# Rescheduling of next-superblock preparation and gather pacing in the GAT edge loop

A Trainium2 kernel in raw Bass, reviewed for correctness before it was run.

## The reference

~~~python
import numpy as np
import jax
import jax.numpy as jnp
def _softmax(x, axis=-1):
    return jax.nn.softmax(x, axis=axis)
def _gelu(x):
    return jax.nn.gelu(x, approximate=True)
def _silu(x):
    return jax.nn.silu(x)
def _sigmoid(x):
    return jax.nn.sigmoid(x)
def _layernorm(x, axis=-1, eps=1e-05):
    m = jnp.mean(x, axis=axis, keepdims=True)
    v = jnp.var(x, axis=axis, keepdims=True)
    return (x - m) / jnp.sqrt(v + eps)
def _scatter_add(tgt, idx, src, axis=0):
    return tgt.at[idx].add(src)
def _segment_sum(src, seg, n):
    return jax.ops.segment_sum(src, seg, n)
kernel_name = 'mk_gnn_preln_d2_gnn_r8_1206c7'
def setup_inputs(seed: int=0):
    np.random.seed(seed)
    _w = jnp.asarray
    def _rec_inputs():
        import jax
        import jax.numpy as jnp
        _gk = jax.random.key(seed)
        x = -0.0003713 + 1 * jax.random.normal(jax.random.fold_in(_gk, 1), (12500, 256), jnp.float32)
        src = jax.random.randint(jax.random.fold_in(_gk, 2), (200000,), 0, 12500, jnp.int32)
        dst = jax.random.randint(jax.random.fold_in(_gk, 3), (200000,), 0, 12500, jnp.int32)
        _o = jnp.argsort(dst, stable=True)
        src = src[_o]
        dst = dst[_o]
        edge_attr_16 = -0.000153872 + 1.00011 * jax.random.normal(jax.random.fold_in(_gk, 12), (200000, 16), jnp.float32)
        edge_attr_4 = 0.0007022 + 0.999661 * jax.random.normal(jax.random.fold_in(_gk, 13), (200000, 4), jnp.float32)
        return (x, src, dst, edge_attr_16, edge_attr_4)
    x, src, dst, edge_attr_16, edge_attr_4 = _rec_inputs()
    def _L0_gnn_setup():
        import jax, jax.numpy as jnp
        import numpy as np
        N, E, C, R, HID = (6250, 62500, 64, 16, 64)
        key = jax.random.key(seed)
        ks = jax.random.split(key, 24)
        g = lambda k, shape, s=1.0: jax.random.normal(k, shape, dtype=jnp.float32) * s
        cs = C ** (-0.5)
        inp = {'h': g(ks[0], (N, 4 * C)), 'edge_index': jax.random.randint(ks[1], (2, E), 0, N), 'edge_sh': g(ks[2], (E, 4)), 'edge_rbf': g(ks[3], (E, R)), 'W_up0': g(ks[4], (C, C), cs), 'W_up1': g(ks[5], (C, C), cs), 'M1': g(ks[6], (R, HID), R ** (-0.5)), 'M2': g(ks[7], (HID, HID), HID ** (-0.5)), 'M3': g(ks[8], (HID, HID), HID ** (-0.5)), 'M4': g(ks[9], (HID, 4 * C), HID ** (-0.5)), 'W_lin0': g(ks[10], (C, C), cs), 'W_lin1': g(ks[11], (C, C), cs), 'Wsc0': g(ks[12], (C, C), cs), 'Wsc1': g(ks[13], (C, C), cs), 'Wc0': g(ks[14], (C, 5)), 'Wc1': g(ks[15], (C, 4)), 'WB0': g(ks[16], (C, C), cs), 'WB1': g(ks[17], (C, C), cs), 'gamma0': jnp.ones((C,), jnp.float32), 'beta0': jnp.zeros((C,), jnp.float32), 'gamma1': jnp.ones((C,), jnp.float32)}
        return inp
    _L0_gnn_all = _L0_gnn_setup()
    _L0_gnn_in = {k: v for k, v in _L0_gnn_all.items() if k in ('W_up0', 'W_up1', 'M1', 'M2', 'M3', 'M4', 'W_lin0', 'W_lin1', 'Wsc0', 'Wsc1', 'Wc0', 'Wc1', 'WB0', 'WB1', 'gamma0', 'beta0', 'gamma1')}
    del _L0_gnn_all
    def _L1_gnn_setup():
        import jax, jax.numpy as jnp
        import numpy as np
        N_NODES = 6250
        N_EDGES = 100000
        IN_FEATS = 256
        OUT_FEATS = 64
        HEADS = 4
        NEG_SLOPE = 0.2
        W_SCALE = 0.05
        def gat_layer(h, src, dst, W, al, ar, b):
            H, F = al.shape
            n = h.shape[0]
            feat = (h @ W).reshape(n, H, F)
            el = jnp.sum(feat * al[None], axis=-1)
            er = jnp.sum(feat * ar[None], axis=-1)
            e = jax.nn.leaky_relu(el[src] + er[dst], NEG_SLOPE)
            m = jax.ops.segment_max(e, dst, num_segments=n)
            ex = jnp.exp(e - m[dst])
            denom = jax.ops.segment_sum(ex, dst, num_segments=n)
            a = ex / denom[dst]
            msg = feat[src] * a[:, :, None]
            out = jax.ops.segment_sum(msg, dst, num_segments=n)
            out = out + b.reshape(1, H, F)
            out = jax.nn.elu(out)
            return out.reshape(n, H * F)
        key = jax.random.key(seed)
        ks = jax.random.split(key, 12)
        h = jax.random.normal(ks[0], (N_NODES, IN_FEATS), dtype=jnp.float32)
        src = jax.random.randint(ks[1], (N_EDGES,), 0, N_NODES, dtype=jnp.int32)
        dst = jax.random.randint(ks[2], (N_EDGES,), 0, N_NODES, dtype=jnp.int32)
        W1 = jax.random.normal(ks[3], (IN_FEATS, HEADS * OUT_FEATS), dtype=jnp.float32) * W_SCALE
        al1 = jax.random.normal(ks[4], (HEADS, OUT_FEATS), dtype=jnp.float32) * W_SCALE
        ar1 = jax.random.normal(ks[5], (HEADS, OUT_FEATS), dtype=jnp.float32) * W_SCALE
        b1 = jnp.zeros((HEADS * OUT_FEATS,), dtype=jnp.float32)
        W2 = jax.random.normal(ks[6], (HEADS * OUT_FEATS, HEADS * OUT_FEATS), dtype=jnp.float32) * W_SCALE
        al2 = jax.random.normal(ks[7], (HEADS, OUT_FEATS), dtype=jnp.float32) * W_SCALE
        ar2 = jax.random.normal(ks[8], (HEADS, OUT_FEATS), dtype=jnp.float32) * W_SCALE
        b2 = jnp.zeros((HEADS * OUT_FEATS,), dtype=jnp.float32)
        return {'h': h, 'src': src, 'dst': dst, 'W1': W1, 'al1': al1, 'ar1': ar1, 'b1': b1, 'W2': W2, 'al2': al2, 'ar2': ar2, 'b2': b2}
    _L1_gnn_all = _L1_gnn_setup()
    _L1_gnn_in = {k: v for k, v in _L1_gnn_all.items() if k in ('W1', 'al1', 'ar1', 'b1', 'W2', 'al2', 'ar2', 'b2')}
    del _L1_gnn_all
    return {'x': x, 'src': src, 'dst': dst, 'edge_attr_16': edge_attr_16, 'edge_attr_4': edge_attr_4, 'L0_gnn_W_up0': _L0_gnn_in['W_up0'], 'L0_gnn_W_up1': _L0_gnn_in['W_up1'], 'L0_gnn_M1': _L0_gnn_in['M1'], 'L0_gnn_M2': _L0_gnn_in['M2'], 'L0_gnn_M3': _L0_gnn_in['M3'], 'L0_gnn_M4': _L0_gnn_in['M4'], 'L0_gnn_W_lin0': _L0_gnn_in['W_lin0'], 'L0_gnn_W_lin1': _L0_gnn_in['W_lin1'], 'L0_gnn_Wsc0': _L0_gnn_in['Wsc0'], 'L0_gnn_Wsc1': _L0_gnn_in['Wsc1'], 'L0_gnn_Wc0': _L0_gnn_in['Wc0'], 'L0_gnn_Wc1': _L0_gnn_in['Wc1'], 'L0_gnn_WB0': _L0_gnn_in['WB0'], 'L0_gnn_WB1': _L0_gnn_in['WB1'], 'L0_gnn_gamma0': _L0_gnn_in['gamma0'], 'L0_gnn_beta0': _L0_gnn_in['beta0'], 'L0_gnn_gamma1': _L0_gnn_in['gamma1'], 'L1_gnn_W1': _L1_gnn_in['W1'], 'L1_gnn_al1': _L1_gnn_in['al1'], 'L1_gnn_ar1': _L1_gnn_in['ar1'], 'L1_gnn_b1': _L1_gnn_in['b1'], 'L1_gnn_W2': _L1_gnn_in['W2'], 'L1_gnn_al2': _L1_gnn_in['al2'], 'L1_gnn_ar2': _L1_gnn_in['ar2'], 'L1_gnn_b2': _L1_gnn_in['b2']}
def reference(x, src, dst, edge_attr_16, edge_attr_4, L0_gnn_W_up0, L0_gnn_W_up1, L0_gnn_M1, L0_gnn_M2, L0_gnn_M3, L0_gnn_M4, L0_gnn_W_lin0, L0_gnn_W_lin1, L0_gnn_Wsc0, L0_gnn_Wsc1, L0_gnn_Wc0, L0_gnn_Wc1, L0_gnn_WB0, L0_gnn_WB1, L0_gnn_gamma0, L0_gnn_beta0, L0_gnn_gamma1, L1_gnn_W1, L1_gnn_al1, L1_gnn_ar1, L1_gnn_b1, L1_gnn_W2, L1_gnn_al2, L1_gnn_ar2, L1_gnn_b2):
    import jax
    import jax.numpy as jnp
    def _L0_gnn_ref(h, edge_index, edge_sh, edge_rbf, W_up0, W_up1, M1, M2, M3, M4, W_lin0, W_lin1, Wsc0, Wsc1, Wc0, Wc1, WB0, WB1, gamma0, beta0, gamma1):
        import jax, jax.numpy as jnp
        import numpy as np
        N, E, C, R, HID = (6250, 62500, 64, 16, 64)
        n = h.shape[0]
        h0 = h[:, :C]
        h1 = h[:, C:].reshape(n, C, 3)
        up0 = h0 @ W_up0
        up1 = jnp.einsum('ncx,cd->ndx', h1, W_up1)
        r = jax.nn.silu(edge_rbf @ M1)
        r = jax.nn.silu(r @ M2)
        r = jax.nn.silu(r @ M3)
        tpw = (r @ M4).reshape(-1, 4, C)
        snd, rcv = (edge_index[0], edge_index[1])
        x0 = up0[snd]
        x1 = up1[snd]
        sh0 = edge_sh[:, 0]
        sh1 = edge_sh[:, 1:]
        inv3 = 1.0 / jnp.sqrt(jnp.float32(3.0))
        m0e = tpw[:, 0] * x0 * sh0[:, None] + tpw[:, 3] * jnp.einsum('ecx,ex->ec', x1, sh1) * inv3
        m1e = tpw[:, 1][:, :, None] * x0[:, :, None] * sh1[:, None, :] + tpw[:, 2][:, :, None] * x1 * sh0[:, None, None]
        msg0 = jax.ops.segment_sum(m0e, rcv, num_segments=n)
        msg1 = jax.ops.segment_sum(m1e, rcv, num_segments=n)
        A0 = msg0 @ W_lin0
        A1 = jnp.einsum('ncx,cd->ndx', msg1, W_lin1)
        sc0 = h0 @ Wsc0
        sc1 = jnp.einsum('ncx,cd->ndx', h1, Wsc1)
        vv = jnp.sum(A1 * A1, -1)
        B0 = Wc0[:, 0] * A0 + Wc0[:, 1] * A0 * A0 + Wc0[:, 2] * vv + Wc0[:, 3] * A0 ** 3 + Wc0[:, 4] * A0 * vv
        B1 = (Wc1[:, 0] + Wc1[:, 1] * A0 + Wc1[:, 2] * A0 * A0 + Wc1[:, 3] * vv)[..., None] * A1
        o0 = B0 @ WB0 + sc0
        o1 = jnp.einsum('ncx,cd->ndx', B1, WB1) + sc1
        eps = jnp.float32(1e-05)
        mu = jnp.mean(o0, 0)
        xc = o0 - mu
        var = jnp.mean(xc * xc, 0)
        n0 = xc * jax.lax.rsqrt(var + eps) * gamma0 + beta0
        nrm1 = jnp.mean(jnp.sum(o1 * o1, -1) / 3.0, 0)
        n1 = o1 * (jax.lax.rsqrt(nrm1 + eps) * gamma1)[None, :, None]
        return jnp.concatenate([n0, n1.reshape(n, 3 * C)], -1)
    def _L1_gnn_ref(h, src, dst, W1, al1, ar1, b1, W2, al2, ar2, b2):
        import jax, jax.numpy as jnp
        import numpy as np
        N_NODES = 6250
        N_EDGES = 100000
        IN_FEATS = 256
        OUT_FEATS = 64
        HEADS = 4
        NEG_SLOPE = 0.2
        W_SCALE = 0.05
        def gat_layer(h, src, dst, W, al, ar, b):
            H, F = al.shape
            n = h.shape[0]
            feat = (h @ W).reshape(n, H, F)
            el = jnp.sum(feat * al[None], axis=-1)
            er = jnp.sum(feat * ar[None], axis=-1)
            e = jax.nn.leaky_relu(el[src] + er[dst], NEG_SLOPE)
            m = jax.ops.segment_max(e, dst, num_segments=n)
            ex = jnp.exp(e - m[dst])
            denom = jax.ops.segment_sum(ex, dst, num_segments=n)
            a = ex / denom[dst]
            msg = feat[src] * a[:, :, None]
            out = jax.ops.segment_sum(msg, dst, num_segments=n)
            out = out + b.reshape(1, H, F)
            out = jax.nn.elu(out)
            return out.reshape(n, H * F)
        h = gat_layer(h, src, dst, W1, al1, ar1, b1)
        h = gat_layer(h, src, dst, W2, al2, ar2, b2)
        return h
    edge_index = jnp.stack([src, dst])
    h = jnp.maximum(_layernorm(x, axis=-1), 0.0)
    x = x + _L0_gnn_ref(h, edge_index, edge_attr_4, edge_attr_16, L0_gnn_W_up0, L0_gnn_W_up1, L0_gnn_M1, L0_gnn_M2, L0_gnn_M3, L0_gnn_M4, L0_gnn_W_lin0, L0_gnn_W_lin1, L0_gnn_Wsc0, L0_gnn_Wsc1, L0_gnn_Wc0, L0_gnn_Wc1, L0_gnn_WB0, L0_gnn_WB1, L0_gnn_gamma0, L0_gnn_beta0, L0_gnn_gamma1)
    h = jnp.maximum(_layernorm(x, axis=-1), 0.0)
    x = x + _L1_gnn_ref(h, src, dst, L1_gnn_W1, L1_gnn_al1, L1_gnn_ar1, L1_gnn_b1, L1_gnn_W2, L1_gnn_al2, L1_gnn_ar2, L1_gnn_b2)
    return x
_drawn_inputs = setup_inputs
def setup_inputs(seed=0):
    import zlib
    import numpy as np
    out = dict(_drawn_inputs(seed))
    spreads = {'L0_gnn_gamma0': (1.0, 0.2),
     'L0_gnn_beta0': (0.0, 0.1),
     'L0_gnn_gamma1': (1.0, 0.2),
     'L1_gnn_b1': (0.0, 0.1),
     'L1_gnn_b2': (0.0, 0.1)}
    factors = {'L1_gnn_al1': 8.0, 'L1_gnn_ar1': 60.555, 'L1_gnn_al2': 64.0, 'L1_gnn_ar2': 196.394}
    for name, (base, spread) in spreads.items():
        noise = np.random.default_rng([zlib.crc32(name.encode()), seed]).standard_normal(out[name].shape)
        drawn = base * np.exp(spread * noise) if base else spread * noise
        out[name] = jnp.asarray(drawn.astype(out[name].dtype))
    for name, factor in factors.items():
        out[name] = (out[name] * factor).astype(out[name].dtype)
    return out
~~~

## The kernel before

This version passed the check below.

Parts that the change does not touch are left out, as marked.

~~~python
from contextlib import ExitStack
import numpy as np
import concourse.bass as bass
from concourse import mybir
F32, I32, BF16 = mybir.dt.float32, mybir.dt.int32, mybir.dt.bfloat16
ALU, ACT = mybir.AluOpType, mybir.ActivationFunctionType
X = mybir.AxisListType.X
P = 128
N, E, C, H, HID, R = 12500, 200000, 64, 4, 64, 16
D = 4 * C
NT = -(-N // P)
NP_ = NT * P
NPAIR = NT // 2
NQUAD = -(-NT // 4)
VALID = N - (NT - 1) * P
HALF = 4 * P
SBT = 32
SB = -(-E // (SBT * P))
T = SB * SBT
EP = T * P
TG = 14
TP = T // TG
CH = EP // P
GR = D + 2 * H
FR = D + H
SPARE = 4
BIG = 1.0e30
SKIP = float(1 << 22)
EPS = 1e-5
assert NT % 2 == 0 and T == TG * TP and EP == P * CH and T % 8 == 0 and SB % 2 == 1
class Signal:
    def __init__(self, sem, per=1, inc=1, ahead=0):
# ... lines 33 to 53 left out
def program(nc, a, out):
# ... lines 55 to 57 left out
    with top:
# ... lines 59 to 62 left out
        def sb(ctx, name, shape, dt=F32):
            return ctx.enter_context(nc.sbuf_tensor(unique(name), shape, dt))
        def pb(ctx, name, shape, dt=F32):
            return ctx.enter_context(nc.psum_tensor(unique(name), shape, dt))
        def sem(name):
            q.sems.append(nc.alloc_semaphore(name=unique(name)))
            return q.sems[-1]
        def dram(name, shape, dt=F32):
            return nc.dram_tensor(name, shape, dt, kind="Internal").ap()
# ... lines 72 to 270 left out
def layer0_nodes(nc, q):
    a, sb, pb = q.a, q.sb, q.pb
    B = 3
# ... lines 274 to 442 left out
def layer0_edges(nc, q):
    a, sb, pb = q.a, q.sb, q.pb
    B = 4
    K = 2 * B
    with ExitStack() as c:
# ... lines 448 to 470 left out
        s_ix = [Signal(q.sem(f"ix{g}"), inc=16) for g in range(B)]
        s_g = [Signal(q.sem(f"g{g}"), per=8, inc=16) for g in range(B)]
        s_mm = Signal(q.sem("mm"), per=6)
        s_si = Signal(q.sem("si"), per=6)
# ... lines 475 to 493 left out
        with nc.Block() as block:
            @block.sync
            def _(eng):
# ... lines 497 to 502 left out
                def harmonics(i, g):
                    eng.dma_start(sh[:, g, :, :].rearrange("p t k -> p (t k)"), a["sh"][i * B + g, :, :]).then_inc(s_sh[g].sem, 16)
                def body(i, last):
                    for k in range(1, K + 1):
                        eng.wait_ge(s_ev.sem, s_ev.at(i, k - 1))
                        eng.nop(nofuse=True)
                        eng.dma_start(out_v[i * K + (k - 1), :, :, :], ost[:, (k - 1) % 4, :, :]).then_inc(s_st[(k - 1) % 4].sem, 16)
                        if k in (4, 8) and not last:
                            eng.wait_ge(s_mm.sem, s_mm.at(i, radial[k]))
                            eng.nop(nofuse=True)
                            features(i + 2, k // 4 - 1)
                        if k % 2 == 1 and not last:
                            eng.wait_ge(s_g[group(k)].sem, s_g[group(k)].at(i))
                            eng.nop(nofuse=True)
                            rows(i + 1, group(k))
                        if k % 2 == 0 and not last:
                            eng.wait_ge(s_msg.sem, s_msg.at(i, k))
                            eng.nop(nofuse=True)
# ... lines 521 to 546 left out
            def _(eng):
                def body(i, last):
                    for g in range(B):
                        eng.wait_ge(s_ix[g].sem, s_ix[g].at(i))
                        eng.wait_ge(s_msg.sem, s_msg.at(i, 2 * g + 2, back=1))
                        eng.nop(nofuse=True)
                        for j in range(8):
                            eng.indirect_dma_start(out=gb[:, g, j, :, :].rearrange("p a c -> p (a c)"), out_offset=None,
                                                   in_=q.table0[:, :],
                                                   in_offset=bass.IndirectOffsetOnAxis(ap=ix[:, g, j:j + 1], axis=0)).then_inc(s_g[g].sem, 16)
                over(eng, body)
            @block.tensor
            def _(eng):
# ... lines 560 to 590 left out
                first_layer(1)
                def body(i, last):
                    for k in range(1, K + 1):
                        if not (last and k == K):
                            eng.wait_ge(s_msg.sem, s_msg.at(i, k - 1))
                            if k in (4, 8):
# ... lines 597 to 599 left out
                        sums(i, k - 1)
                        if k in radial and not (last and k > 2):
                            eng.wait_ge(s_si.sem, s_si.at(i, radial[k] - 1))
                            if k in (4, 8):
# ... lines 604 to 613 left out
            def _(eng):
# ... lines 615 to 647 left out
                choose(0, 1)
                def body(i, last):
                    for k in range(1, K + 1):
                        if not (last and k == K):
                            squares(i, k + 1)
                            if k % 2 == 0:
# ... lines 654 to 656 left out
                        evac(i, k - 1)
                        if k in radial and not (last and k > 2):
                            eng.wait_ge(s_mm.sem, s_mm.at(i, radial[k]))
                            silu({0: r[0][:, :, :], 1: r[1][:, :, :], 2: r3[:, 1 - pair(k), :, :]}[k % 4])
# ... lines 661 to 663 left out
            def _(eng):
# ... lines 665 to 671 left out
                eng.tensor_scalar(m4[:, 3 * C:D], m4[:, 3 * C:D], float(np.float32(1.0) / np.sqrt(np.float32(3.0))), None, ALU.mult).then_inc(s_m4, 1)
                def body(i, last):
                    n = 0
                    def own(ins):
# ... lines 676 to 679 left out
                    for k in range(1, K + 1):
# ... lines 681 to 686 left out
                        if k % 2 == 1:
                            eng.wait_ge(s_g[g].sem, s_g[g].at(i))
                            eng.wait_ge(s_sh[g].sem, s_sh[g].at(i))
                        eng.wait_ge(dv.sem, dv.at(i, n))
# ... lines 691 to 709 left out
def stitch(nc, q, sums, cw, name):
# ... lines 711 to 713 left out
    CK = T // 4
# ... lines 715 to 871 left out
def layer0_update(nc, q):
    a, sb, pb = q.a, q.sb, q.pb
    RB = 3
    with ExitStack() as c:
# ... lines 876 to 901 left out
        with nc.Block() as block:
            @block.sync
            def _(eng):
# ... lines 905 to 922 left out
                for g in range(NQUAD):
                    if g > 0 and g + RB - 1 < NQUAD:
                        eng.wait_ge(s_pO, g)
                        load(g + RB - 1)
# ... lines 927 to 1085 left out
def layer0_norm_and_gat_nodes(nc, q):
    a, sb, pb = q.a, q.sb, q.pb
    B = 3
# ... lines 1089 to 1246 left out
def gat_output(nc, q, n):
    a, sb, pb = q.a, q.sb, q.pb
    B = 3
    with ExitStack() as c:
# ... lines 1251 to 1275 left out
        with nc.Block() as block:
# ... lines 1277 to 1300 left out
            def _(eng):
# ... lines 1302 to 1314 left out
                for g in range(NQUAD):
                    if g + 2 < NQUAD:
                        gather(g + 2)
                    if n == 1 and g > 0:
                        scatter(g - 1)
                if n == 1:
# ... lines 1321 to 1324 left out
            def _(eng):
# ... lines 1326 to 1328 left out
                def scaled(g):
# ... lines 1330 to 1337 left out
                    eng.wait_ge(dv.sem, k)
                    if n == 1 and g >= B:
                        eng.wait_ge(s_pZ, g - B + 1)
                    if n == 2 and g >= B:
                        eng.wait_ge(s_out[g % B], 16 * times(g - B, B))
                    k = dv.up(eng.tensor_tensor(o[:, 0:m, :].rearrange("p t (h c) -> p t h c", c=C), r[:, 0:m, 0:D].rearrange("p t (h c) -> p t h c", c=C),
                                                bc(rd[:, 0:m, :], 3, [P, m, H, C]), ALU.mult))
                    eng.wait_ge(dv.sem, k)
                    k = dv.up(eng.tensor_tensor(o[:, 0:m, :], o[:, 0:m, :], bc(bias[:, :], 1, [P, m, D]), ALU.add))
                    eng.wait_ge(dv.sem, k)
                    eng.tensor_scalar(e[:, 0:m, :], o[:, 0:m, :], 0.0, None, ALU.min).then_inc(s_v, 1)
                def elu(g):
                    m, o, e = size(g), v[g % B], ex[g % B]
                    eng.wait_ge(s_ex, g + 1)
                    if n == 1:
                        eng.scalar_tensor_tensor(o[:, 0:m, :], e[:, 0:m, :], -1.0, o[:, 0:m, :], ALU.add, ALU.max).then_inc(s_u, 1)
                    else:
                        k = dv.up(eng.scalar_tensor_tensor(o[:, 0:m, :], e[:, 0:m, :], -1.0, o[:, 0:m, :], ALU.add, ALU.max))
                        eng.wait_ge(s_x1[g % B], 16 * times(g, B))
                        eng.wait_ge(dv.sem, k)
                        eng.tensor_tensor(o[:, 0:m, 0:C], o[:, 0:m, 0:C], x1[g % B][:, 0:m, 0:C], ALU.add)
                        u = o[:, 0:m, C:D].rearrange("p t (c x) -> p t c x", x=3)
                        eng.tensor_tensor(u, u, x1[g % B][:, 0:m, C:D].rearrange("p t (x c) -> p t c x", c=C), ALU.add).then_inc(s_u, 1)
                if n == 1:
                    eng.wait_ge(s_w, 48)
                    for k in range(2):
                        m = dv.up(eng.tensor_tensor(wt[:, :, :], we[:, :, 0:D], bc(alr[:, k, :], 1, [P, 2, D]), ALU.mult))
                        eng.wait_ge(dv.sem, m)
                        eng.tensor_reduce(we[:, :, D + k * H:D + (k + 1) * H],
                                          wt[:, :, :].rearrange("p j (h c) -> p j h c", c=C), X, ALU.add).then_inc(s_we, 1)
                        eng.wait_ge(s_we, k + 1)
                scaled(0)
                for g in range(NQUAD):
                    if g + 1 < NQUAD:
                        scaled(g + 1)
                    elu(g)
            @block.scalar
            def _(eng):
                def exps(g):
                    eng.wait_ge(s_v, g + 1)
                    eng.activation(ex[g % B][:, 0:size(g), :], ex[g % B][:, 0:size(g), :], ACT.Exp).then_inc(s_ex, 1)
                def across(g):
                    m = size(g) * P
                    eng.wait_ge(s_pZ, g + 1)
                    if g > 1:
                        eng.wait_ge(s_pF, g - 1)
                    eng.activation(hT[g % 2][:, :, 0:m], pZ[g % 2][:, :, 0:m], ACT.Copy).then_inc(s_h, 1)
                def results(g):
                    eng.wait_ge(s_pF, g + 1)
                    if g > 1:
                        eng.wait_ge(s_tab[g % 2], 32 * times(g - 2, 2))
                        eng.wait_ge(s_sc[g % 2], moved(g - 2, 2))
                    eng.activation(f[g % 2][:, 0:size(g), :], pF[:, 0:size(g), 0:GR], ACT.Copy).then_inc(s_f, 1)
                for g in range(NQUAD + 2):
                    if g < NQUAD:
                        exps(g)
                    if n == 1 and 0 < g <= NQUAD:
                        across(g - 1)
                    if n == 1 and g > 1:
                        results(g - 2)
            if n == 1:
                @block.tensor
                def _(eng):
                    def turned(g):
                        eng.wait_ge(s_u, g + 1)
                        if g > 1:
                            eng.wait_ge(s_h, g - 1)
                        for i in range(size(g)):
                            for j in range(2):
                                ins = eng.transpose(pZ[g % 2][:, j, i * P:(i + 1) * P], v[g % B][:, i, j * P:(j + 1) * P], q.ident[:, :])
                        ins.then_inc(s_pZ, 1)
                    def features(g):
                        eng.wait_ge(s_h, g + 1)
                        if g > 0:
                            eng.wait_ge(s_f, g)
                        for i in range(size(g)):
                            for j in range(2):
                                ins = eng.matmul(pF[:, i, 0:GR], hT[g % 2][:, j, i * P:(i + 1) * P], we[:, j, :], start=j == 0, stop=j == 1)
                        ins.then_inc(s_pF, 1)
                    eng.wait_ge(s_we, 2)
                    for g in range(NQUAD + 1):
                        if g < NQUAD:
                            turned(g)
                        if g > 0:
                            features(g - 1)
def gat_edges(nc, q, n):
    a, sb, pb = q.a, q.sb, q.pb
    NQ = SBT // 4
    W, DEN, MAX, EL = range(4)
    with ExitStack() as c:
        held = sb(c, "held", [P, 2, CH])
        ini = sb(c, "ini", [P, H])
        er = sb(c, f"er_g{n}", [P, SB, P])
        ix = sb(c, f"ix_g{n}", [P, 2, SBT], I32)
        gb = sb(c, f"gb_g{n}", [P, 2, SBT, FR])
        ch = gb[:, 1, :, :].rearrange("p t f -> p (t f)")[:, 0:CH * H]
        elc = sb(c, f"elc{n}", [P, H, SBT])
        fs, mm_, ee, ww, dn = (sb(c, f"{x}{n}", [P, P]) for x in ("fs", "mm_", "ee", "ww", "dn"))
        dm = sb(c, f"dm_g{n}", [P, 2, SBT, 2 * H])
        sel = sb(c, f"sel_g{n}", [P, 4, 4, P])
        ost = sb(c, f"ost_g{n}", [P, 4, 4, GR])
        pI = pb(c, f"pI{n}", [P, 4, P])
        pW = [pb(c, f"pW{k}_{n}", [P, 4, P]) for k in range(2)]
        po = [pb(c, f"po{k}_{n}", [P, 2, D]) for k in range(4)]
        nm = lambda x: f"{x}_g{n}"
        s_ini, s_ch, s_held, s_io, s_er = (q.sem(nm(x)) for x in ("ini", "ch", "held", "io", "er"))
        s_out = [q.sem(nm(f"out{k}")) for k in range(2)]
        s_ix = [Signal(q.sem(nm(f"ix{p}")), inc=16) for p in range(2)]
        s_g = [Signal(q.sem(nm(f"g{p}")), per=SBT, inc=16) for p in range(2)]
        s_elc = Signal(q.sem(nm("elc")))
        s_elT = Signal(q.sem(nm("elT")))
        s_d = Signal(q.sem(nm("d")))
        s_w = Signal(q.sem(nm("w")))
        s_den = Signal(q.sem(nm("den")))
        s_wT = Signal(q.sem(nm("wT")))
        s_we = Signal(q.sem(nm("we")))
        s_msg = Signal(q.sem(nm("msg")), per=NQ)
        s_sum = Signal(q.sem(nm("sum")), per=2 * NQ, ahead=2)
        s_ev = Signal(q.sem(nm("ev")), per=2 * NQ, ahead=1)
        s_st = [Signal(q.sem(nm(f"st{p}")), per=NQ // 4, inc=16, ahead=1) for p in range(4)]
        dv = Signal(q.sem(nm("dv")), per=6)
        out_v = q.sums1.rearrange("(b j p) c -> b p j c", j=4, p=P)
        def over(eng, body, first):
            first()
            with eng.Fori(0, SB // 2) as i:
                for p in range(2):
                    body(i * 2 + p, i, p, False)
            body(SB - 1, SB // 2, 0, True)
        assert SB % 2 == 1 and NQ == 8
        with nc.Block() as block:
            @block.sync
            def _(eng):
                def indices(s, p):
                    eng.dma_start(ix[:, p, :].rearrange("p (g j) -> p g j", j=8),
                                  a["src_cols"].rearrange("(s g) p j -> s p g j", g=4)[s, :, :, :]).then_inc(s_ix[p].sem, 16)
                def body(s, i, p, last):
                    if not last:
                        eng.wait_ge(s_g[p].sem, s_g[p].at(i))
                        eng.nop(nofuse=True)
                        indices(i * 2 + (p + 2), p)
                    for k in range(1, NQ + 1):
                        eng.wait_ge(s_ev.sem, s_ev.at(s, 2 * k))
                        eng.nop(nofuse=True)
                        eng.dma_start(out_v[s * NQ + (k - 1), :, :, :], ost[:, k % 4, :, :]).then_inc(s_st[k % 4].sem, 16)
                def first():
                    for s in s_st:
                        eng.sem_inc(s.sem, s.base)
                    indices(0, 0)
                    indices(1, 1)
                    eng.dma_start(ch, q.er_start.rearrange("(p e) h -> p (e h)", p=P)).then_inc(s_ch, 16)
                    for h in range(H):
                        eng.wait_ge(s_held, h + 1)
                        eng.dma_start(q.er_edge.rearrange("h (p e) -> h p e", p=P)[h, :, :], held[:, h % 2, :]).then_inc(s_out[h % 2], 16)
                    for s in s_out:
                        eng.wait_ge(s, 8 * H)
                    view = q.er_edge.rearrange("h (s t e) -> h t s e", t=SBT, e=P)
                    for h in range(H):
                        eng.dma_start(er[h * SBT:(h + 1) * SBT, :, :], view[h, :, :, :]).then_inc(s_er, 16)
                over(eng, body, first)
                eng.wait_ge(s_ix[1].sem, s_ix[1].at(SB // 2))
                for s in s_st:
                    eng.wait_ge(s.sem, s.at(SB - 1))
            @block.gpsimd
            def _(eng):
                def first():
                    eng.indirect_dma_start(out=ini[:, :], out_offset=None, in_=q.er_d, in_offset=col(q.chunk_node, 0)).then_inc(s_ini, 16)
                def body(s, i, p, last):
                    if p == 1:
                        eng.wait_ge(s_held, H)
                    eng.wait_ge(s_ix[p].sem, s_ix[p].at(i))
                    for k in range(1, NQ + 1):
                        eng.wait_ge(s_sum.sem, s_sum.at(s, 2 * k, back=2))
                        eng.nop(nofuse=True)
                        for j in range(4 * k - 4, 4 * k):
                            eng.indirect_dma_start(out=gb[:, p, j, :], out_offset=None, in_=q.table1[:, :],
                                                   in_offset=bass.IndirectOffsetOnAxis(ap=ix[:, p, j:j + 1], axis=0)).then_inc(s_g[p].sem, 16)
                over(eng, body, first)
            @block.tensor
            def _(eng):
                def el_rows(s, p):
                    eng.wait_ge(s_elc.sem, s_elc.at(s))
                    eng.transpose(pW[p][:, EL, :], elc[:, :, :].rearrange("p h t -> p (h t)"), q.ident[:, :]).then_inc(s_elT.sem, 1)
                def weights_back(s, p):
                    eng.wait_ge(s_w.sem, s_w.at(s))
                    eng.wait_ge(s_den.sem, s_den.at(s))
                    eng.transpose(pW[p][:, W, :], ww[:, :], q.ident[:, :])
                    eng.transpose(pW[p][:, MAX, :], mm_[:, :], q.ident[:, :])
                    eng.transpose(pW[p][:, DEN, :], dn[:, :], q.ident[:, :]).then_inc(s_wT.sem, 1)
                def first():
                    eng.sem_inc(s_sum.sem, s_sum.base)
                    el_rows(0, 0)
                    weights_back(0, 0)
                def body(s, i, p, last):
                    for k in range(1, NQ + 1):
                        eng.wait_ge(s_msg.sem, s_msg.at(s, k))
                        for x in range(2):
                            eng.wait_ge(s_ev.sem, s_ev.at(s, 2 * k + x - 5))
                            for j in range(2):
                                tl = 4 * (k - 1) + 2 * x + j
                                ins = eng.matmul(po[2 * (k % 2) + x][:, j, :], sel[:, k % 4, 2 * x + j, :], gb[:, p, tl, 0:D], start=True, stop=True)
                            ins.then_inc(s_sum.sem, 1)
                        if k == NQ - 3 and not last:
                            el_rows(s + 1, 1 - p)
                        if k == NQ - 1 and not last:
                            weights_back(s + 1, 1 - p)
                over(eng, body, first)
            @block.scalar
            def _(eng):
                def el_side_by_side(s, i, p):
                    eng.wait_ge(s_g[p].sem, s_g[p].at(i))
                    eng.activation(elc[:, :, :], gb[:, p, :, D:FR].rearrange("p t h -> p h t"), ACT.Copy).then_inc(s_elc.sem, 1)
                def weights(s):
                    eng.wait_ge(s_d.sem, s_d.at(s))
                    eng.activation(ww[:, :], ee[:, :], ACT.Exp).then_inc(s_w.sem, 1)
                def segments(s, p):
                    eng.wait_ge(s_wT.sem, s_wT.at(s))
                    for k in (DEN, MAX):
                        ins = eng.activation(dm[:, p, :, (k - DEN) * H:(k - DEN + 1) * H],
                                             pW[p][:, k, :].rearrange("p (h t) -> p t h", t=SBT), ACT.Copy)
                    ins.then_inc(s_we.sem, 1)
                def first():
                    eng.sem_inc(s_ev.sem, s_ev.base)
                    el_side_by_side(0, 0, 0)
                    weights(0)
                    segments(0, 0)
                def body(s, i, p, last):
                    eng.wait_ge(s_we.sem, s_we.at(s))
                    for k in range(1, NQ + 1):
                        eng.wait_ge(s_st[k % 4].sem, s_st[k % 4].at(s, (k - 1) // 4))
                        eng.activation(ost[:, k % 4, :, D:GR], dm[:, p, 4 * (k - 1):4 * k, :], ACT.Copy)
                        for x in range(2):
                            eng.wait_ge(s_sum.sem, s_sum.at(s, 2 * k + x - 1))
                            eng.activation(ost[:, k % 4, 2 * x:2 * x + 2, 0:D], po[2 * (k % 2) + x][:, :, :], ACT.Copy).then_inc(s_ev.sem, 1)
                        if k == NQ - 3 and not last:
                            el_side_by_side(s + 1, i + p, 1 - p)
                        if k == NQ - 2 and not last:
                            weights(s + 1)
                        if k == NQ - 1 and not last:
                            segments(s + 1, 1 - p)
                over(eng, body, first)
            @block.vector
            def _(eng):
                def weights(s, p):
                    er_s = er[:, bass.ds(s, 1), :].rearrange("p a e -> p (a e)")
                    f_m, b_m = (m[:, bass.ds(s, 1), :].rearrange("p a e -> p (a e)") for m in (q.start_f, q.start_b))
                    el = pW[p][:, EL, :]
                    eng.wait_ge(s_elT.sem, s_elT.at(s))
                    eng.tensor_tensor_scan(fs[:, :], f_m, el, -BIG, ALU.add, ALU.max).then_inc(dv.sem, 1)
                    eng.tensor_tensor(ee[:, :], el, er_s, ALU.add).then_inc(dv.sem, 1)
                    eng.wait_ge(dv.sem, dv.at(s, 1))
                    eng.tensor_tensor_scan(mm_[:, ::-1], b_m, fs[:, ::-1], -BIG, ALU.add, ALU.max).then_inc(dv.sem, 1)
                    eng.wait_ge(dv.sem, dv.at(s, 2))
                    eng.scalar_tensor_tensor(ee[:, :], ee[:, :], 0.2, ee[:, :], ALU.mult, ALU.max).then_inc(dv.sem, 1)
                    eng.wait_ge(dv.sem, dv.at(s, 3))
                    eng.tensor_tensor(mm_[:, :], mm_[:, :], er_s, ALU.add).then_inc(dv.sem, 1)
                    eng.wait_ge(dv.sem, dv.at(s, 5))
                    eng.scalar_tensor_tensor(mm_[:, :], mm_[:, :], 0.2, mm_[:, :], ALU.mult, ALU.max).then_inc(dv.sem, 1)
                    eng.wait_ge(dv.sem, dv.at(s, 6))
                    eng.tensor_tensor(ee[:, :], ee[:, :], mm_[:, :], ALU.subtract).then_inc(s_d.sem, 1)
                def denominators(s):
                    same = q.same_f[:, bass.ds(s, 1), :].rearrange("p a e -> p (a e)")
                    eng.wait_ge(s_w.sem, s_w.at(s))
                    eng.tensor_tensor_scan(dn[:, :], same, ww[:, :], 0.0, ALU.mult, ALU.add).then_inc(s_den.sem, 1)
                def first():
                    eng.tensor_copy(pI[:, 0, :], q.iota_f[:, :]).then_inc(s_io, 1)
                    eng.wait_ge(s_ini, 16)
                    eng.wait_ge(s_ch, 16)
                    for h in range(H):
                        if h > 1:
                            eng.wait_ge(s_out[h % 2], 16 * (h // 2))
                        eng.tensor_tensor_scan(held[:, h % 2, :], q.samep[:, :], ch.rearrange("p (e h) -> p e h", h=H)[:, :, h], ini[:, h:h + 1], ALU.mult, ALU.add).then_inc(s_held, 1)
                    eng.wait_ge(s_io, 1)
                    eng.wait_ge(s_er, 16 * H)
                    weights(0, 0)
                    denominators(0)
                def body(s, i, p, last):
                    eng.wait_ge(s_we.sem, s_we.at(s))
                    for k in range(1, NQ + 1):
                        tl = slice(4 * (k - 1), 4 * k)
                        eng.wait_ge(s_sum.sem, s_sum.at(s, 2 * k - 8))
                        eng.tensor_tensor(sel[:, k % 4, :, :], bc(q.lastpos[:, bass.ds(s * SBT + 4 * (k - 1), 4)], 2, [P, 4, P]),
                                          bc(pI[:, 0, :], 1, [P, 4, P]), ALU.is_equal)
                        f = gb[:, p, tl, 0:D].rearrange("p t (h c) -> p t h c", c=C)
                        w = pW[p][:, W, :].rearrange("p (h t) -> p t h", t=SBT)[:, tl, :]
                        eng.tensor_tensor(f, f, bc(w, 3, [P, 4, H, C]), ALU.mult).then_inc(s_msg.sem, 1)
                        if k == NQ - 3 and not last:
                            weights(s + 1, 1 - p)
                        if k == NQ - 1 and not last:
                            denominators(s + 1)
                over(eng, body, first)
def kernel(**inputs):
    import numpy as _np
    import concourse.bacc as _bacc
    from concourse import mybir as _mybir
    from concourse.bass_utils import run_bass_kernel_spmd as _run
    by_plane = lambda y: _np.concatenate([y[:, :C], y[:, C:].reshape(-1, C, 3).transpose(0, 2, 1).reshape(-1, 3 * C)], axis=1)
    x = by_plane(_np.asarray(inputs["x"]))
    src, dst = _np.asarray(inputs["src"]), _np.asarray(inputs["dst"])
    pad = EP - E
    srcp = _np.concatenate([src, _np.zeros(pad + SPARE * 1024, src.dtype)])
    dstp = _np.concatenate([dst, _np.full(pad, N, dst.dtype)])
    rbf = _np.concatenate([_np.asarray(inputs["edge_attr_16"]), _np.zeros((pad + SPARE * 1024, R), _np.float32)])
    sh = _np.concatenate([_np.asarray(inputs["edge_attr_4"]), _np.zeros((pad + SPARE * 1024, 4), _np.float32)])
    arrays = {
        "x": _np.concatenate([x, _np.zeros((NP_ - N, D), x.dtype)]),
        "src_cols": srcp.reshape(EP // 1024 + SPARE, 8, P).transpose(0, 2, 1),
        "dst_rows": dstp.reshape(T, P),
        "dst_line": _np.concatenate([_np.full(1, -1, dst.dtype), dstp, _np.full(1, -2, dst.dtype)]),
        "rbf": rbf.reshape(-1, 2, 2, 2, 2 * P, R).transpose(0, 1, 3, 5, 2, 4).reshape(-1, 4 * R, HALF),
        "sh": sh.reshape(EP // 1024 + SPARE, 8, P, 4).transpose(0, 2, 1, 3).reshape(-1, P, 32),
    }
    for k, v in inputs.items():
        if k[:2] in ("L0", "L1"):
            arrays[k] = _np.asarray(v)
    arrays["L1_gnn_W1"] = by_plane(arrays["L1_gnn_W1"].T).T
    arrays = {k: _np.ascontiguousarray(v) for k, v in arrays.items()}
    nc = _bacc.Bacc("TRN2", target_bir_lowering=False, num_devices=1)
    a = {k: nc.dram_tensor("in_" + k, v.shape, _mybir.dt.from_np(v.dtype), kind="ExternalInput").ap() for k, v in arrays.items()}
    out = nc.dram_tensor("out", (NP_, D), F32, kind="ExternalOutput").ap()
    program(nc, a, out)
    r = _run(nc, [{"in_" + k: v for k, v in arrays.items()}], core_ids=[0])
    return r.results[0]["out"][:N]
~~~

## The change

The change moves the preparation of the next superblock's attention weights towards the end of the current superblock on the tensor, scalar and vector engines. It also has the vector engine follow the progress of the next superblock's row gathers, staying a fixed two groups behind them for the first six groups of each trip. The work then stalls less in the middle of a superblock, and the vector engine keeps pace with the gathers that feed it. The arithmetic and the buffers stay as they were.

~~~diff
--- before.py
+++ after.py
@@ -1535,11 +1535,11 @@
                             for j in range(2):
                                 tl = 4 * (k - 1) + 2 * x + j
                                 ins = eng.matmul(po[2 * (k % 2) + x][:, j, :], sel[:, k % 4, 2 * x + j, :], gb[:, p, tl, 0:D], start=True, stop=True)
                             ins.then_inc(s_sum.sem, 1)
-                        if k == NQ - 3 and not last:
+                        if k == NQ - 1 and not last:
                             el_rows(s + 1, 1 - p)
-                        if k == NQ - 1 and not last:
+                        if k == NQ and not last:
                             weights_back(s + 1, 1 - p)
                 over(eng, body, first)
             @block.scalar
             def _(eng):
@@ -1569,11 +1569,11 @@
                             eng.wait_ge(s_sum.sem, s_sum.at(s, 2 * k + x - 1))
                             eng.activation(ost[:, k % 4, 2 * x:2 * x + 2, 0:D], po[2 * (k % 2) + x][:, :, :], ACT.Copy).then_inc(s_ev.sem, 1)
                         if k == NQ - 3 and not last:
                             el_side_by_side(s + 1, i + p, 1 - p)
-                        if k == NQ - 2 and not last:
+                        if k == NQ - 1 and not last:
                             weights(s + 1)
-                        if k == NQ - 1 and not last:
+                        if k == NQ and not last:
                             segments(s + 1, 1 - p)
                 over(eng, body, first)
             @block.vector
             def _(eng):
@@ -1613,17 +1613,19 @@
                 def body(s, i, p, last):
                     eng.wait_ge(s_we.sem, s_we.at(s))
                     for k in range(1, NQ + 1):
                         tl = slice(4 * (k - 1), 4 * k)
+                        if k <= NQ - 2 and not last:
+                            eng.wait_ge(s_g[1 - p].sem, s_g[1 - p].at(i + p, 4 * (k + 2)))
                         eng.wait_ge(s_sum.sem, s_sum.at(s, 2 * k - 8))
                         eng.tensor_tensor(sel[:, k % 4, :, :], bc(q.lastpos[:, bass.ds(s * SBT + 4 * (k - 1), 4)], 2, [P, 4, P]),
                                           bc(pI[:, 0, :], 1, [P, 4, P]), ALU.is_equal)
                         f = gb[:, p, tl, 0:D].rearrange("p t (h c) -> p t h c", c=C)
                         w = pW[p][:, W, :].rearrange("p (h t) -> p t h", t=SBT)[:, tl, :]
                         eng.tensor_tensor(f, f, bc(w, 3, [P, 4, H, C]), ALU.mult).then_inc(s_msg.sem, 1)
-                        if k == NQ - 3 and not last:
+                        if k == NQ - 1 and not last:
                             weights(s + 1, 1 - p)
-                        if k == NQ - 1 and not last:
+                        if k == NQ and not last:
                             denominators(s + 1)
                 over(eng, body, first)
 def kernel(**inputs):
     import numpy as _np
~~~

## The check

The check is the build for the chip, then a run in the instruction-level simulator with its race detector on. The run must end, and the outputs must be finite and agree with the reference within bounds. The ways it can end:

A. it passes
B. a data race: two accesses to the same memory (SBUF, PSUM or DRAM) that nothing orders, a PSUM bank conflict among them
C. a semaphore race: a wait that different increments can meet, or an increment or clear that is not ordered with a wait and can change what the wait sees
D. deadlock or hang: instructions wait on each other for ever, whether the build finds the cycle, the simulator stops, or the run times out
E. NaN or inf turns up in an output or on the way
F. wrong values: finite, but they differ from the reference by more than the check allows
G. a read of memory that was never written or still holds another tile's data, or an access out of bounds
H. the build refuses the kernel: no space, an operand or instruction that the hardware rules do not allow, or a check of the builder such as low-precision accumulation
I. the chip stops the program with an error

## The review, before the run

The change moves six calls in `gat_edges` and adds one new wait on the vector engine. `SB` is 49 and `NQ` is 8, so the loop runs 24 pairs and then one last superblock on parity 0.

**Cycles between engines.** The new chain for superblock s+1 is:
- The scalar engine runs `el_side_by_side` after k=5, and the tensor engine runs `el_rows` after k=7.
- Vector `weights` runs after k=7, scalar `weights` after k=7, and `denominators` after k=8.
- `weights_back` runs after tensor k=8, and `segments` after scalar k=8.

Tensor k=7 needs message 7 and `s_ev` 10, which scalar k=5 gives. Tensor k=8 needs message 8 and `s_ev` 12, which scalar k=6 gives. Scalar k=7 needs sum 14, issued before `el_rows`. Scalar k=8 needs sum 16, issued before `weights_back`. There is no cycle.

**Can the new wait starve?** Gathers for s+1 need `s_sum.at(s, 2 * k, back=2)`, which are the sums of s-1. Their indices were loaded early in sync's trip s-1. For p=1 they also need `s_held`, raised in `first()`. All of these are reachable without the waiting vector trip. The index `i + p` with parity `1 - p` matches `el_side_by_side(s + 1, i + p, 1 - p)`. At k=6 the count is 32, the full trip. The last trip is excluded.

**PSUM.** `pW[1-p]` last served s-1. Its messages and segments are finished before `el_rows(s + 1)` writes. The vector reads of EL finish before `s_d`, hence before `s_w` and `weights_back`. The scalar reads of DEN and MAX precede `s_we`, which the vector engine awaits before it reads W. The `po` reuse waits are untouched.

**SBUF.** `ww`, `mm_` and `dn` are rewritten only after `s_we(s)`, which follows the transposes that read them. `ee` is protected by `s_w`. `elc` is rewritten after sums that follow its transpose. `dm` is written and read by the scalar engine with its own `s_we` wait between. `sel` keeps its four-deep guard. The `gb` overwrites remain gated by sums of s-2. The six `dv` increments still match `per=6`.

**Numerics, shapes and space.** No operand, shape or allocation changes.

**Least trusted place.** This is `eng.wait_ge(s_g[1 - p].sem, s_g[1 - p].at(i + p, 4 * (k + 2)))`. One trip puts 32 separate indirect DMAs on this semaphore, 16 each, 512 in all. The new targets above the trip's start are 192, 256, 320, 384, 448 and 512. Every other use of `s_g` in `gat_edges` waits for the whole 512.

Nothing orders one gather's completion against the next. The Pool loop issues four gathers and goes on when an old sum is present; it never waits for the gathers themselves.

The move makes this plainer. `s_we(s)` now comes after `weights_back(s)`, which the tensor engine runs after k=8 of s-1. So the sums releasing all eight groups are already issued when the vector engine reaches k=1. Up to 32 gathers can be in flight while it waits for 192.

The first twelve need not supply those 192 increments; parts of later gathers can. The Trainium skill's page on DMA says that completion counts of several transfers sharing a semaphore do not tell which one landed, and advises one semaphore per in-flight slot. The visible code otherwise follows this: `s_st` has four semaphores, and `s_ix` and `s_out` have two.

No data hangs on the early count, because the full wait in `el_side_by_side` still guards the reads through `s_we`. Values would therefore be right. The wait itself is still ambiguous at k=1 to 5, and a detector that checks which increments can meet a wait should object. The remaining doubt is whether it treats DMAs of one Pool queue as completing in order.

Chances: A 0.30, B 0.04, C 0.58, D 0.04, E 0.005, F 0.01, G 0.01, H 0.01, I 0.005.

Forecast: C

## The result

The version failed with a semaphore race.

~~~text
SemaphoreRace: DVE (I-16375) waits for semaphore $110 g1_g1_1 >= 192, which can be met by Pool (I-9841) (incremented it to 16), Pool (I-9844) (incremented it to 32), Pool (I-9847) (incremented it to 48), Pool (I-9850) (incremented it to 64), Pool (I-9857) (incremented it to 80), Pool (I-9860) (incremented it to 96), Pool (I-9863) (incremented it to 112), Pool (I-9866) (incremented it to 128), Pool (I-9873) (incremented it to 144), Pool (I-9876) (incremented it to 160), Pool (I-9879) (incremented it to 176), Pool (I-9882) (incremented it to 192) and also by Pool (I-9905) (incremented it to 272), Pool (I-9908) (incremented it to 288), Pool (I-9911) (incremented it to 304), Pool (I-9914) (incremented it to 320), Pool (I-9921) (incremented it to 336), Pool (I-9924) (incremented it to 352), Pool (I-9927) (incremented it to 368), Pool (I-9930) (incremented it to 384), Pool (I-9937) (incremented it to 400), Pool (I-9940) (incremented it to 416), Pool (I-9943) (incremented it to 432), Pool (I-9946) (incremented it to 448): on hardware the wait may pass after either.
~~~

## The repair

A later version passed the same check. Against the failing version:

~~~diff
--- before.py
+++ after.py
@@ -1437,19 +1437,19 @@
         sel = sb(c, f"sel_g{n}", [P, 4, 4, P])
         ost = sb(c, f"ost_g{n}", [P, 4, 4, GR])
         pI = pb(c, f"pI{n}", [P, 4, P])
         pW = [pb(c, f"pW{k}_{n}", [P, 4, P]) for k in range(2)]
         po = [pb(c, f"po{k}_{n}", [P, 2, D]) for k in range(4)]
         nm = lambda x: f"{x}_g{n}"
         s_ini, s_ch, s_held, s_io, s_er = (q.sem(nm(x)) for x in ("ini", "ch", "held", "io", "er"))
         s_out = [q.sem(nm(f"out{k}")) for k in range(2)]
         s_ix = [Signal(q.sem(nm(f"ix{p}")), inc=16) for p in range(2)]
-        s_g = [Signal(q.sem(nm(f"g{p}")), per=SBT, inc=16) for p in range(2)]
+        s_g = [[Signal(q.sem(nm(f"g{p}_{k}")), per=4, inc=16) for k in range(1, NQ + 1)] for p in range(2)]
         s_elc = Signal(q.sem(nm("elc")))
         s_elT = Signal(q.sem(nm("elT")))
         s_d = Signal(q.sem(nm("d")))
         s_w = Signal(q.sem(nm("w")))
         s_den = Signal(q.sem(nm("den")))
         s_wT = Signal(q.sem(nm("wT")))
         s_we = Signal(q.sem(nm("we")))
         s_msg = Signal(q.sem(nm("msg")), per=NQ)
         s_sum = Signal(q.sem(nm("sum")), per=2 * NQ, ahead=2)
@@ -1465,25 +1465,23 @@
             body(SB - 1, SB // 2, 0, True)
         assert SB % 2 == 1 and NQ == 8
         with nc.Block() as block:
             @block.sync
             def _(eng):
                 def indices(s, p):
                     eng.dma_start(ix[:, p, :].rearrange("p (g j) -> p g j", j=8),
                                   a["src_cols"].rearrange("(s g) p j -> s p g j", g=4)[s, :, :, :]).then_inc(s_ix[p].sem, 16)
                 def body(s, i, p, last):
-                    if not last:
-                        eng.wait_ge(s_g[p].sem, s_g[p].at(i))
-                        eng.nop(nofuse=True)
-                        indices(i * 2 + (p + 2), p)
                     for k in range(1, NQ + 1):
                         eng.wait_ge(s_ev.sem, s_ev.at(s, 2 * k))
                         eng.nop(nofuse=True)
+                        if k == 1 and not last:
+                            indices(i * 2 + (p + 2), p)
                         eng.dma_start(out_v[s * NQ + (k - 1), :, :, :], ost[:, k % 4, :, :]).then_inc(s_st[k % 4].sem, 16)
                 def first():
                     for s in s_st:
                         eng.sem_inc(s.sem, s.base)
                     indices(0, 0)
                     indices(1, 1)
                     eng.dma_start(ch, q.er_start.rearrange("(p e) h -> p (e h)", p=P)).then_inc(s_ch, 16)
                     for h in range(H):
                         eng.wait_ge(s_held, h + 1)
@@ -1504,19 +1502,19 @@
                 def body(s, i, p, last):
                     if p == 1:
                         eng.wait_ge(s_held, H)
                     eng.wait_ge(s_ix[p].sem, s_ix[p].at(i))
                     for k in range(1, NQ + 1):
                         eng.wait_ge(s_sum.sem, s_sum.at(s, 2 * k, back=2))
                         eng.nop(nofuse=True)
                         for j in range(4 * k - 4, 4 * k):
                             eng.indirect_dma_start(out=gb[:, p, j, :], out_offset=None, in_=q.table1[:, :],
-                                                   in_offset=bass.IndirectOffsetOnAxis(ap=ix[:, p, j:j + 1], axis=0)).then_inc(s_g[p].sem, 16)
+                                                   in_offset=bass.IndirectOffsetOnAxis(ap=ix[:, p, j:j + 1], axis=0)).then_inc(s_g[p][k - 1].sem, 16)
                 over(eng, body, first)
             @block.tensor
             def _(eng):
                 def el_rows(s, p):
                     eng.wait_ge(s_elc.sem, s_elc.at(s))
                     eng.transpose(pW[p][:, EL, :], elc[:, :, :].rearrange("p h t -> p (h t)"), q.ident[:, :]).then_inc(s_elT.sem, 1)
                 def weights_back(s, p):
                     eng.wait_ge(s_w.sem, s_w.at(s))
                     eng.wait_ge(s_den.sem, s_den.at(s))
@@ -1538,31 +1536,33 @@
                             ins.then_inc(s_sum.sem, 1)
                         if k == NQ - 1 and not last:
                             el_rows(s + 1, 1 - p)
                         if k == NQ and not last:
                             weights_back(s + 1, 1 - p)
                 over(eng, body, first)
             @block.scalar
             def _(eng):
                 def el_side_by_side(s, i, p):
-                    eng.wait_ge(s_g[p].sem, s_g[p].at(i))
+                    eng.wait_ge(s_g[p][NQ - 1].sem, s_g[p][NQ - 1].at(i))
                     eng.activation(elc[:, :, :], gb[:, p, :, D:FR].rearrange("p t h -> p h t"), ACT.Copy).then_inc(s_elc.sem, 1)
                 def weights(s):
                     eng.wait_ge(s_d.sem, s_d.at(s))
                     eng.activation(ww[:, :], ee[:, :], ACT.Exp).then_inc(s_w.sem, 1)
                 def segments(s, p):
                     eng.wait_ge(s_wT.sem, s_wT.at(s))
                     for k in (DEN, MAX):
                         ins = eng.activation(dm[:, p, :, (k - DEN) * H:(k - DEN + 1) * H],
                                              pW[p][:, k, :].rearrange("p (h t) -> p t h", t=SBT), ACT.Copy)
                     ins.then_inc(s_we.sem, 1)
                 def first():
                     eng.sem_inc(s_ev.sem, s_ev.base)
+                    for g in s_g[0][:-1]:
+                        eng.wait_ge(g.sem, g.at(0))
                     el_side_by_side(0, 0, 0)
                     weights(0)
                     segments(0, 0)
                 def body(s, i, p, last):
                     eng.wait_ge(s_we.sem, s_we.at(s))
                     for k in range(1, NQ + 1):
                         eng.wait_ge(s_st[k % 4].sem, s_st[k % 4].at(s, (k - 1) // 4))
                         eng.activation(ost[:, k % 4, :, D:GR], dm[:, p, 4 * (k - 1):4 * k, :], ACT.Copy)
                         for x in range(2):
@@ -1609,19 +1609,20 @@
                     eng.wait_ge(s_io, 1)
                     eng.wait_ge(s_er, 16 * H)
                     weights(0, 0)
                     denominators(0)
                 def body(s, i, p, last):
                     eng.wait_ge(s_we.sem, s_we.at(s))
                     for k in range(1, NQ + 1):
                         tl = slice(4 * (k - 1), 4 * k)
                         if k <= NQ - 2 and not last:
-                            eng.wait_ge(s_g[1 - p].sem, s_g[1 - p].at(i + p, 4 * (k + 2)))
+                            for g in s_g[1 - p][0 if k == 1 else k + 1:k + 2]:
+                                eng.wait_ge(g.sem, g.at(i + p))
                         eng.wait_ge(s_sum.sem, s_sum.at(s, 2 * k - 8))
                         eng.tensor_tensor(sel[:, k % 4, :, :], bc(q.lastpos[:, bass.ds(s * SBT + 4 * (k - 1), 4)], 2, [P, 4, P]),
                                           bc(pI[:, 0, :], 1, [P, 4, P]), ALU.is_equal)
                         f = gb[:, p, tl, 0:D].rearrange("p t (h c) -> p t h c", c=C)
                         w = pW[p][:, W, :].rearrange("p (h t) -> p t h", t=SBT)[:, tl, :]
                         eng.tensor_tensor(f, f, bc(w, 3, [P, 4, H, C]), ALU.mult).then_inc(s_msg.sem, 1)
                         if k == NQ - 1 and not last:
                             weights(s + 1, 1 - p)
                         if k == NQ and not last:
~~~

## Which parts matter

Each of these was run through the same check:

- only the part of the repair at lines 1474 to 1477 (from `if not last:`) of the failing version: failed with a semaphore race, as before
- only the part of the repair at lines 1481 to 1481 (from `eng.dma_start(out_v[s * NQ + (k - 1), :, :, :], ost[:, k % 4, :, :]).t`) of the failing version: failed with a semaphore race, as before
- the repair without its part at lines 1481 to 1481 (from `eng.dma_start(out_v[s * NQ + (k - 1), :, :, :], ost[:, k % 4, :, :]).t`) of the failing version: deadlocked ("DeadlockException: Deadlock detected! / simulate(): machine quiescent with 6 timeline(s) still parked — deadlock: /   core 0 I-10507: parked on SemWait { wait: SyncWait { sync_type: semaphore, id: 133, ant_name: Some("sum_g1_1"), wait_mode: sem_ge_reg, wait_value: None, wait_reg: Some("Activation_tmp_10504") }, receive_overhead_ns: 8 }")

## Why

**The fault.** The change adds this wait to the vector engine's `body`:

`eng.wait_ge(s_g[1 - p].sem, s_g[1 - p].at(i + p, 4 * (k + 2)))`

In the failing version `s_g[p]` is one semaphore with `per=SBT, inc=16`. A trip puts 32 indirect DMAs on it, 16 each, which makes 512. For k=1 to 6 the wait asks for 12, 16, 20, 24, 28 and 32 gathers, that is 192, 256, 320, 384, 448 and 512. Only the last is the full count.

The semaphore in the message, `g1_g1_1`, is the one of parity 1. Its listed increments start at 16, so these are its first gathers, those of superblock 1. The vector trip that waits for them at 192 is s=0, p=0, k=1.

The author of that threshold needs gathers 1 to 12 to be the ones that reach it. The message lists those twelve, 16 to 192. It then lists twelve others, 272 to 448, which are gathers 17 to 28, groups 5 to 7. Twelve increments of 16 from either set make 192.

Nothing orders the sets. The Pool loop issues all eight groups of superblock 1 after `s_held`, `s_ix` and `s_sum.at(s, 2 * k, back=2)`. For s=1 the last of these reaches back before the first sums. By the names `ahead=2` and `back=2`, the seed `eng.sem_inc(s_sum.sem, s_sum.base)` meets it; `Signal` itself is left out. Inside this trip Pool does not wait for one gather before it issues the next.

**What removes it.** The repair gives each group of four gathers its own semaphore, with `per=4`, and Pool increments `s_g[p][k - 1]`. The vector engine waits for groups 1 to 3 at k=1, and for group k+2 at k=2 to 6. Each wait asks for a full trip's count of its semaphore, so no other group's gathers can meet it. This is a cure and not a silencing.

**What follows from the split.** `el_side_by_side` now waits directly only for group 8. The other groups reach it through the vector engine: the scalar call after k=5 follows sum 10, which follows message 5, which follows the vector wait for group 7 and those before it. For superblock 0 no earlier vector trip exists, so `first()` waits for the other seven groups.

**The sync parts.** The old sync wait used `s_g[p].sem`, which no longer exists. The repair moves `indices` behind `s_ev.at(s, 2 * k)` at k=1. That evacuation follows `s_we`, which follows the gathers of s, so `ix` is still free. Each of the two sync parts alone left the semaphore race, so neither cures it by itself.

Without the insertion at 1481 the run deadlocked. Lines 1474 to 1477 delete the only later `indices` call, and nothing replaces it. Counted in code order: Pool at s=2 waits for `s_ix[0].at(1)`, a count that no remaining DMA brings. The vector engine at s=1, k=1 then waits for the gathers of superblock 2. The tensor engine waits for message 1 of s=1, and the scalar engine for its first sum. That fits the parked Activation wait on `sum_g1_1`. The two sync parts belong together. That run stopped on the deadlock, and not on the race.

**Not settled.** The split was not run by itself. Deleting the new wait altogether might be a smaller repair, since the version before had none (not run). Why the message leaves out groups 4 and 8, and what the sixth parked timeline is, is not shown. Only the 192 wait is named; those for 256 to 448 are ambiguous by the same arithmetic.

## On a chip

The ambiguity is real on a chip: the Trainium skill's DMA page states that transfers in flight on one semaphore can fill each other's count. By the printed code it would probably do no harm to the values here, because the reads of the gathered rows still follow the full-count wait in `el_side_by_side`, so an early pass would only spoil the pacing (not run).

## The review in hindsight

The forecast was right, and the step that decided it was "Nothing orders one gather's completion against the next", joined to the count of 192 out of 512. The message names exactly that wait and that threshold. The doubt the review left open, whether the detector takes DMAs of one Pool queue to complete in order, is settled for a wait on part of their count on one semaphore: there it does not.

One argument does not fit the trip that failed. The review said the sums releasing all eight groups are issued because `weights_back(s)` runs "after k=8 of s-1". The message is about s=0, where `weights_back(0, 0)` runs in `first()` and no earlier trip exists. There the release comes from `eng.sem_inc(s_sum.sem, s_sum.base)`. The conclusion stands, but the first trip should have been worked out by itself.

The review's finding that the reads stay guarded by the full wait agrees with the outcome, which was reported as a semaphore race and not as a data race.

## What to carry to other kernels

When a wait is added on a semaphore that several DMAs in flight share, compare its threshold with the full count of those DMAs; anything less can be met by the wrong ones, even if they were issued in order on one queue. To follow progress by groups, give each group its own semaphore, wait for its full count, and check that no later trip's DMAs on that semaphore can meet the wait in place of the counted ones. The check rejected such a wait here although no data read rests on it. When the semaphore is split, go through every other wait on it, and keep a producer that sat beside a deleted wait, or its consumers will park.
